# A change to a kernel

A Trainium2 kernel in raw Bass. Each change is traced through the code before it is run; then its result is given, and at the end why.

## The inputs

From the reference program:

~~~python
kernel_name = 'mk_hybrid_d1_jaxref_r8_848a8b'
~~~

The reference program's inputs, by name, type and shape:

~~~text
L0_attn_a_x: float32 [4, 512, 256]
L0_attn_a_Wq: float32 [256, 256]
L0_attn_a_bq: float32 [256]
L0_attn_a_Wk: float32 [64, 256]
L0_attn_a_bk: float32 [64]
L0_attn_a_Wv: float32 [64, 256]
L0_attn_a_bv: float32 [64]
L0_attn_a_Wo: float32 [256, 256]
L0_attn_a_bo: float32 [256]
L0_attn_b_Wq: float32 [256, 256]
L0_attn_b_Wk: float32 [256, 256]
L0_attn_b_Wv: float32 [256, 256]
L0_attn_b_Wo: float32 [256, 256]
L0_attn_b_lambda_q1: float32 [8]
L0_attn_b_lambda_k1: float32 [8]
L0_attn_b_lambda_q2: float32 [8]
L0_attn_b_lambda_k2: float32 [8]
L0_attn_b_subln_weight: float32 [16]
L0_ffn_Wg: float32 [16, 256]
L0_ffn_W1: float32 [16, 176, 256]
L0_ffn_W3: float32 [16, 176, 256]
L0_ffn_W2: float32 [16, 256, 176]
L0_ffn_Ws1: float32 [352, 256]
L0_ffn_Ws3: float32 [352, 256]
L0_ffn_Ws2: float32 [256, 352]
~~~

## The kernel

This version passes the check below. Parts that the changes do not touch are left out, as marked.

~~~python
from contextlib import ExitStack
import math
import numpy as np
import concourse.bass as bass
from concourse import mybir
F32 = mybir.dt.float32
BF16 = mybir.dt.bfloat16
I32 = mybir.dt.int32
ACT = mybir.ActivationFunctionType
ALU = mybir.AluOpType
X = mybir.AxisListType.X
ds = bass.ds
P = 128
B, T, E = 4, 512, 256
TB = T // P
NT = B * TB
CE = E // P
G = 8
# ... lines 19 to 34 left out
MASK = -3.0e38
# ... lines 36 to 38 left out
TOPK = 4
TH = NT // 2
SLOTS = 48
# ... lines 42 to 54 left out
def build(nc, ins, out):
    ctx = ExitStack()
    with ctx:
# ... lines 58 to 80 left out
        xg = arena[:, o_g:o_w].rearrange("p (q e) -> p q e", q=4)
        xgT = arena[:, o_w:o_w + 512].rearrange("p (a c t) -> p a c t", a=2, c=CE)
        hs = arena[:, o_w + 512:o_w + 1024].rearrange("p (a i) -> p a i", a=2)
        hsT = arena[:, o_w + 1024:o_w + 1536].rearrange("p (a c t) -> p a c t", a=2, c=2)
        yt = arena[:, o_w + 1536:o_w + 2560].rearrange("p (q e) -> p q e", q=4)
        gate = arena[:, o_w + 2560:o_w + 2560 + 2 * INTER].rearrange("p (a i) -> p a i", a=2)
        r16 = arena[:, o_w:o_w + 2048].rearrange("p (a t i j) -> p a t i j", a=2, t=TB, i=NE)
        arena2 = sb("arena2", [P, 2 * 16 * T // 2])
        qT = arena2[:, 0:16 * T // 2].bitcast(BF16).rearrange("p (r t) -> p r t", r=16)
        kT = arena2[:, 16 * T // 2:].bitcast(BF16).rearrange("p (r t) -> p r t", r=16)
        w2 = arena2[:, :].rearrange("p (c e d) -> p c e d", c=2, e=NE)
        scratch = sb("scratch", [P, 3 * 320 + G * TB * 34 + T])
        def part(start, width):
            return scratch[:, start:start + width]
        oT_sb = part(960, T)
        bm2 = sb("bm2", [P, 16, 4])
        nm = sb("nm", [P, 2, TB, 16])
        nr = sb("nr", [P, 2, TB, 16])
        ms = sb("ms", [P, TB, 2, 3, 8], BF16)
        mT = sb("mT", [48, T], BF16)
        rec = sb("rec", [P, 2, 16])
        otmp = sb("otmp", [P, 2, 16, 16])
        osq = sb("osq", [P, 2, TB, 32])
        ss = sb("ss", [P, NT, 16])
        lam = sb("lam", [P, 8])
        lamv = sb("lamv", [P, 4, D])
        coef = sb("coef", [P, 16])
        mv = sb("mv", [P, NT, 2])
        bst = sb("bst", [P, 2, 6])
        px_b = sb("px_b", [P, 3])
        rstd = sb("rstd", [P, NT])
        nw = sb("nw", [P, 4, NT])
        xn = sb("xn", [P, TB, E])
        xnT2 = sb("xnT2", [P, 2, CE, T])
        xnT = xnT2[:, 0]
        c_f = sb("c_f", [P, 128 + 16 + 256 + TH + SLOTS + TOPK])
        c_b = sb("c_b", [P, 128 + 256 + 256 + 256], BF16)
        wqkv = sb("wqkv", [P, CE, 768])
        wo = sb("wo", [P, CE, E])
        bv = sb("bv", [P, 64])
        bo = sb("bo", [P, E])
        gsub = sb("gsub", [P, 16])
        wg = sb("wg", [P, CE, NE])
        y_flat = y_sb[:, :, :].rearrange("p t e -> p (t e)")
        gathered = [arena[:, o_x:o_s].rearrange("p (n e) -> p n e", e=E), y_sb]
        sil = sb("sil", [P, 2, T])
        hw = sb("hw", [P, 2, T])
        sc = part(0, 2 * TH * NE).rearrange("p (a t e) -> p a t e", a=2, t=TH)
        sx = part(256, TH * NE).rearrange("p (t e) -> p t e", t=TH)
        rank = part(384, TH * NE).rearrange("p (t e) -> p t e", t=TH)
        slot = part(512, TH * NE).rearrange("p (t e) -> p t e", t=TH)
        before = part(640, (TH + 1) * NE).rearrange("p (t e) -> p t e", t=TH + 1)
        s1 = part(784, 3 * TH).rearrange("p (a t) -> p a t", a=3)
        gm = part(808, TH * 4).rearrange("p (t g) -> p t g", t=TH)
        g4 = part(840, 2 * TH * 16).rearrange("p (a t i j) -> p a t i j", a=2, t=TH, i=4)
        g1 = part(1096, 3 * TH * 4).rearrange("p (a t g) -> p a t g", a=3, t=TH)
        nt = part(1192, 4 * NE).rearrange("p (a e) -> p a e", a=4)
        slot_f = part(1256, TH * TOPK).rearrange("p (t k) -> p t k", t=TH)
        tile_f = part(1288, SLOTS)
        pick = part(1336, 2 * TH * TOPK * NE).rearrange("p (a t k e) -> p a t k e", a=2, t=TH, k=TOPK)
        taken = sb("taken", [P, TH, NE], BF16)
        slot_i = sb("slot_i", [P, NT, TOPK], I32)
        wk = sb("wk", [P, NT, TOPK])
        tile_e = sb("tile_e", [P, NJ], I32)
        zero = hw[:, 0, 0:E]
        x_slots = [nc.dram_tensor(f"x_slots{h}", (SLOTS * P, E), F32).ap() for h in range(2)]
        q_d = {s: nc.dram_tensor("q_" + s, (B, 2, 6, P, T), BF16).ap() for s in "ab"}
        k_d = {s: nc.dram_tensor("k_" + s, (B, BLOCKS[s] - 2, 3, P, T), BF16).ap() for s in "ab"}
        y_slots = [nc.dram_tensor(f"y_slots{h}", (SLOTS * P, E), F32).ap() for h in range(2)]
        pair_ps = ctx.enter_context(nc.psum_tensor("pair_ps", [P, RINGP, 2, 512], F32))
        st_ps = pair_ps[:, 0:2].rearrange("p r a c -> p r (a c)")
        s_ps = pair_ps[:, 2]
        o_ps = ctx.enter_context(nc.psum_tensor("o_ps", [P, 512], F32))
        t_ps = ctx.enter_context(nc.psum_tensor("t_ps", [P, 512], F32))
        t_bf = t_ps[:, :].bitcast(BF16)
        ident_f = c_f[:, 0:128]
        o = 128
        low4 = c_f[:, o:o + 16]
        low16 = c_f[:, o + 16:o + 272]
        steps = c_f[:, o + 272:o + 272 + TH]
        tiles_i = c_f[:, o + 272 + TH:o + 272 + TH + SLOTS]
        ranks_i = c_f[:, o + 272 + TH + SLOTS:o + 272 + TH + SLOTS + TOPK]
        ident_b = c_b[:, 0:128]
        mask_s = c_b[:, 128:384]
        mask_t = c_b[:, 384:640]
        upper = c_b[:, 640:768]
        ones = c_b[:, 768:896]
        def out_ps(t):
            return st_ps[:, t % 2, t // 2 % 2 * 512:t // 2 % 2 * 512 + E]
        def logits_ps(hf):
            return s_ps[:, hf, 256 * hf:256 * hf + TH * NE]
        S = {}
        def sm(name):
            if name not in S:
                S[name] = sem(name)
            return S[name]
        def hold(eng, name, value):
            eng.wait_ge(sm(name), value)
            eng.sem_inc(sm("passed"), 1)
        def fill_at(kind, n, u):
            return 10 * n + 2 * u + (1 if kind == "S" else 0)
        def pair_at(kind, n, u):
            return fill_at(kind, n, u) % RINGP
        def first_units(s, b, k):
            spread = (0, 2, 3, 5, 6, 8, 9, 10, 12)
            late = (0, 0, 0, 0, 0, 0, 2, 4, 6)
            phase = b - (2 if s == "a" else 1)
            if phase < 0:
                return range(0)
            if phase == 0:
                return range(late[k], late[k + 1])
            return range(12 * phase - 6 + spread[k], 12 * phase - 6 + spread[k + 1])
        def rest_units(s):
            return range(18 if s == "a" else 30, SPAIRS * LOOK)
        def ahead(s, n):
            return n if s == "b" else 0
        def kept(s, i, n):
            per = 48 if i % 2 == 0 else 16
            return per * (n + (B if s == "b" and i < 3 else 0))
        def past(f, n):
            return n if f == "h" else 0
        block = ctx.enter_context(nc.Block())
        x_d = ins["x"].rearrange("b (t p) e -> p (b t) e", p=P)
        out_d = out.rearrange("b (t p) e -> p (b t) e", p=P)
        def sp_attn_weights(sp, s):
            n = s + "_w"
            if s == "a":
                sp.dma_start(wo[:], ins["a_wo"].rearrange("(c p) n -> p c n", p=P)).then_inc(sm("a_wo"), 16)
                sp.dma_start(bo[:], ins["a_bo"].partition_broadcast(P)).then_inc(sm("a_wo"), 16)
            else:
                sp.dma_start(wqkv[:], ins["b_wqkv"].rearrange("(c p) n -> p c n", p=P)).then_inc(sm(n), 16)
                sp.dma_start(gsub[:], ins["b_g"].partition_broadcast(P)).then_inc(sm(n), 16)
                for j, l in enumerate(("lq1", "lk1", "lq2", "lk2")):
                    sp.dma_start(lamv[:, j, :], ins["b_" + l].partition_broadcast(P)).then_inc(sm(n), 16)
        def sp_move_maxima(sp, s, hp):
            sp.wait_ge(sm(s + "_m_evac"), hp + 1)
            h0 = 8 * (hp % 2)
            for par in range(2):
                r = 64 * par + KQ
                sp.dma_start(qT[r:r + 3, h0:h0 + 8, :], mT[24 * par:24 * par + 24, :]).then_inc(sm(s + "_m_rows"), 16)
        def sp_stacks(sp, s, m, name):
            b, g = m // G, m % G
            for par in range(2):
                lo, h0 = 64 * par, 8 * par + 2 * (g % 4)
                q = q_d[s][b, g // 4].rearrange("a (d h) t -> (a d) (h t)", h=16)
                sp.dma_start(qT[lo:lo + KQ, 2 * g:2 * g + 2, :].rearrange("p r t -> p (r t)"),
                             q[:, h0 * T:(h0 + 2) * T]).then_inc(sm(name), 16)
                if s == "b":
                    k, dst, w = k_d[s][b, g // 4], kT[lo:lo + KQ, 2 * g:2 * g + 2, :], 2
                else:
                    k, dst, w, h0 = k_d[s][b, 0], kT[lo:lo + KQ, g:g + 1, :], 1, 8 * par + g
                k = k.rearrange("a (d h) t -> (a d) (h t)", h=16)[:, h0 * T:(h0 + w) * T]
                dst = dst.rearrange("p r t -> p (r t)")
                for r, rows in ((0, 24), (24, 16), (40, 8)):
                    sp.dma_start(dst[r:r + rows], k[0:rows]).then_inc(sm(name), 16)
        def sp_store_parts(sp, s, b):
            n = BLOCKS[s]
            for i in range(n):
                sp.wait_ge(sm(s + "_lo"), n * b + i + 1)
                if i % 2 == 0:
                    q = q_d[s][b, i // 2].rearrange("a p t -> p a t")
                    for part, a, m in ((0, 0, 3), (1, 3, 2), (2, 5, 1)):
                        sp.dma_start(q[:, a:a + m], parts[:, i, part].unsqueeze(1).to_broadcast([P, m, T]))\
                            .then_inc(sm(f"kept{i}"), 16)
                else:
                    sp.dma_start(k_d[s][b, i // 2].rearrange("a p t -> p a t"), parts[:, i]).then_inc(sm(f"kept{i}"), 16)
        def sp_attn(sp, s):
            sp_store_parts(sp, s, 0)
# ... lines 249 to 266 left out
            for n in range(SLOT_N - G):
# ... lines 268 to 271 left out
                if s == "a":
                    h, i = n // 12, n % 12
                    sp.dma_start(x_slots[h][i * 4 * P:(i + 1) * 4 * P, :].rearrange("(a p) e -> p a e", p=P),
                                 zero.unsqueeze(1).to_broadcast([P, 4, E])).then_inc(sm("slots_clear"), 16)
# ... lines 276 to 312 left out
        def _(sp):
# ... lines 314 to 317 left out
            sp.dma_start(y_flat[:, 0:896], ins["c_b"]).then_inc(sm("to_cast"), 16)
# ... lines 319 to 348 left out
        def pool_m_split(pool, s, hp):
# ... lines 350 to 353 left out
            ch(pool.tensor_copy(ms[:, :, :, 0, :], m))
            ch(pool.tensor_tensor(rest, m, ms[:, :, :, 0, :], ALU.subtract))
            ch(pool.tensor_copy(ms[:, :, :, 1, :], rest))
            pool.tensor_tensor(ms[:, :, :, 2, :], rest, ms[:, :, :, 1, :], ALU.subtract).then_inc(sm(s + "_m_split"), 1)
        def pool_causal(pool, s, n, u):
# ... lines 359 to 362 left out
            elif u < 4:
# ... lines 364 to 437 left out
        def act_v(act, b, u):
            t = TB * b + u
            act.wait_ge(sm("b_v"), t + 1)
            ps = pair_ps[:, 0, u % 2, 0:256].rearrange("p (g h c) -> p g h c", g=G, h=2)
            act.activation(v_all[:, :, t, 0:16], ps[:, :, 0, :], ACT.Copy)
            act.activation(v_all[:, :, t, 17:33], ps[:, :, 1, :], ACT.Copy).then_inc(sm("b_v_done"), 1)
        def act_block(act, s, b, i):
            j = BLOCKS[s] * b + i
            act.wait_ge(sm(s + "_pj"), j + 1)
            ps = pair_ps[:, 0, i % 2]
            if s == "a":
                if b > 0:
                    act.wait_ge(sm("a_lo"), 3 * b - 2 + i)
                act.activation(px[:, i], ps, ACT.Identity, bias=px_b[:, i:i + 1]).then_inc(sm("a_px"), 1)
# ... lines 452 to 455 left out
            else:
                if b > 0:
                    act.wait_ge(sm(f"kept{i}"), kept(s, i, b))
                act.activation(parts[:, i, 0], ps, ACT.Copy).then_inc(sm("b_hi"), 1)
# ... lines 460 to 642 left out
        def dve_prologue(dve, s):
# ... lines 644 to 651 left out
            if s == "a":
                dve.wait_ge(sm("to_cast"), 16)
                dve.tensor_copy(c_b[:], y_flat[:, 0:896]).then_inc(sm("cast"), 1)
# ... lines 655 to 672 left out
        def dve_max(dve, s, m, u, at):
# ... lines 674 to 676 left out
            src = pair_ps[:, at]
# ... lines 678 to 680 left out
            elif u < 4:
# ... lines 682 to 701 left out
        def dve_norm(dve, s, n):
# ... lines 703 to 705 left out
            if s == "a":
                ch = Chain(dve, sm("norm_chain"), n)
                ch(dve.reciprocal(rec[:, 0, :], o3[:, :, D]))
                dve.tensor_tensor(y_sb[:, b * TB:(b + 1) * TB, 32 * g:32 * g + 32].rearrange("p t (h d) -> p t h d", d=D),
                                  o3[:, :, 0:D].rearrange("p (t h) d -> p t h d", t=TB),
                                  rec[:, 0, :].rearrange("p (t h) -> p t h", t=TB).unsqueeze(3).to_broadcast([P, TB, HG, D]),
                                  ALU.mult).then_inc(sm("a_norm_done"), 1)
            else:
# ... lines 714 to 716 left out
                dve.tensor_tensor(otmp[:, n % 2], o3[:, :, 0:16], rec[:, 1, :].unsqueeze(2).to_broadcast([P, 16, 16]),
# ... lines 718 to 741 left out
        def dve_out(dve, s):
# ... lines 743 to 749 left out
            def prepare(t):
                if s == "a":
                    ch(dve.tensor_tensor(x_sb[:, t, :], x_sb[:, t, :], bo[:], ALU.add))
                else:
                    y = y_sb[:, t, :].rearrange("p (h c) -> p h c", h=16)
                    ch(dve.tensor_tensor(y, y, ss[:, t, :].unsqueeze(2).to_broadcast([P, 16, 16]), ALU.mult))
                    dve.tensor_tensor(y, y, gsub[:].unsqueeze(1).to_broadcast([P, 16, 16]), ALU.mult)\
# ... lines 757 to 768 left out
        def dve_ffn(dve, f):
# ... lines 770 to 774 left out
            def scores(hf):
# ... lines 776 to 779 left out
                dve.tensor_tensor(sx[:], lg, s1[:, 0, :].unsqueeze(2).to_broadcast([P, TH, NE]), ALU.subtract)\
# ... lines 781 to 784 left out
                ch(dve.tensor_tensor(w, w, s1[:, 2, :].unsqueeze(2).to_broadcast([P, TH, NE]), ALU.mult))
                ch(dve.tensor_reduce(gm[:], w.rearrange("p t (g e) -> p t g e", g=4), X, ALU.max))
                gj = gm[:].unsqueeze(2).to_broadcast([P, TH, 4, 4])
                gi = gm[:].unsqueeze(3).to_broadcast([P, TH, 4, 4])
                l4 = low4.unsqueeze(1).to_broadcast([P, TH, 16])
# ... lines 790 to 798 left out
                ch(dve.tensor_tensor(sv, w.rearrange("p t (g e) -> p t g e", g=4),
                                     g1[:, 1].unsqueeze(3).to_broadcast([P, TH, 4, 4]), ALU.mult))
                ch(dve.tensor_tensor(sv, sv, g1[:, 2].unsqueeze(3).to_broadcast([P, TH, 4, 4]), ALU.add))
            def ranks(h):
                part = sx[:, TB * h:TB * h + TB, :]
                sj = part.unsqueeze(2).to_broadcast([P, TB, NE, NE])
                si = part.unsqueeze(3).to_broadcast([P, TB, NE, NE])
# ... lines 806 to 808 left out
                ch(dve.tensor_tensor(f1, f1, low16.unsqueeze(1).to_broadcast([P, TB, 256]), ALU.mult))
# ... lines 810 to 813 left out
            def slots(hf):
# ... lines 815 to 822 left out
                ch(dve.tensor_tensor(c8, before[:, TH, :].unsqueeze(2).to_broadcast([P, NE, TH]),
                                     steps.unsqueeze(1).to_broadcast([P, NE, TH]), ALU.is_gt))
                ch(dve.tensor_reduce(nt[:, 0, :], c8, X, ALU.add))
                c16 = flat[:, 0:NE * NE].rearrange("p (i j) -> p i j", i=NE)
                ch(dve.tensor_tensor(c16, low16.rearrange("p (i j) -> p i j", i=NE),
                                     nt[:, 0, :].unsqueeze(1).to_broadcast([P, NE, NE]), ALU.mult))
# ... lines 829 to 832 left out
                ch(dve.tensor_tensor(slot[:], slot[:], nt[:, 3, :].unsqueeze(1).to_broadcast([P, TH, NE]), ALU.add))
            def assign(hf):
                flat = r16.rearrange("p a t i j -> p (a t i j)")
                sh = [P, TH, TOPK, NE]
                ch(dve.tensor_tensor(pick[:, 0], rank[:].unsqueeze(2).to_broadcast(sh),
                                     ranks_i.unsqueeze(1).unsqueeze(3).to_broadcast(sh), ALU.is_equal))
                ch(dve.tensor_tensor(pick[:, 1], pick[:, 0], slot[:].unsqueeze(2).to_broadcast(sh), ALU.mult))
                ch(dve.tensor_reduce(slot_f[:], pick[:, 1], X, ALU.add))
                dve.tensor_copy(slot_i[:, hf * TH:hf * TH + TH, :], slot_f[:]).then_inc(sm("e_slots"), 1)
                ch(dve.tensor_tensor(pick[:, 0], pick[:, 0], sc[:, hf].unsqueeze(2).to_broadcast(sh), ALU.mult))
                ch(dve.tensor_reduce(wk[:, hf * TH:hf * TH + TH, :], pick[:, 0], X, ALU.add))
                c48 = flat[:, 0:SLOTS * NE].rearrange("p (j e) -> p j e", e=NE)
                ch(dve.tensor_tensor(c48, tiles_i.unsqueeze(2).to_broadcast([P, SLOTS, NE]),
                                     nt[:, 2, :].unsqueeze(1).to_broadcast([P, SLOTS, NE]), ALU.is_ge))
# ... lines 847 to 944 left out
        def pe_v(pe, s, b, u):
# ... lines 946 to 950 left out
            elif b > 0:
# ... lines 952 to 965 left out
        def pe_piece(pe, s, b, k):
            if k == 0:
                pe_turn(pe, s, b, 0)
                pe_turn(pe, s, b, 1)
            elif k <= 2:
                pe_v(pe, s, b, k - 1)
                pe_turn(pe, s, b, k + 1)
            elif k == 3:
                pe_v(pe, s, b, 2)
                pe_v(pe, s, b, 3)
            elif k - 4 < BLOCKS[s]:
                pe_block(pe, s, b, k - 4)
        def pe_first_scores(pe, s, i):
            m, u = i // SPAIRS, i % SPAIRS
            if u == 0:
                pe_stack_in(pe, s, m)
            if i >= 2:
                pe.wait_ge(sm(s + "_max_done"), i - 1)
            pe_scores(pe, s, m, u, 1 + i % 2)
            if i == 5 * SPAIRS - 1:
                pe.wait_ge(sm(s + "_xnT"), NT)
                pe_m_tr(pe, s, 0)
        def pe_stack_in(pe, s, m):
            pe.wait_ge(sm(f"in{m % 2}"), IN_DMAS * (m // 2 + 1 + ahead(s, SLOT_N // 2)))
        def pe_prologue(pe, s):
            for b in range(B):
                for k in range(8):
                    pe_piece(pe, s, b, k)
                    for i in first_units(s, b, k):
                        pe_first_scores(pe, s, i)
            for i in rest_units(s):
                pe_first_scores(pe, s, i)
        def q_of(g, h, n, a, b_):
            r = 64 * (h % 2)
            return qT[r:r + n, 2 * g + h // 2, a:b_]
        def k_of(s, g, h, n, a, b_):
            r = 64 * (h % 2)
            return kT[r:r + n, (2 * g + h // 2) if s == "b" else g, a:b_]
        def pe_unit(pe, s, n, u):
            g = n % G
            at = pair_at("T", n, u)
            at = pair_ps[:, at]
            for part in range(1 if u < 2 else 2):
                for bank in range(2):
                    ps = at[:, bank]
                    if u < 2:
                        h = 2 * u + bank
                        mm = pe.matmul(ps, k_of(s, g, h, KM, 0, P), q_of(g, h, KM, 0, T), start=True, stop=True,
                                       skip_group_check=True)
                    elif u < 4:
                        h = 2 * (u - 2) + bank
                        if part == 0:
                            mm = pe.matmul(ps[:, P:T], k_of(s, g, h, KM, P, 2 * P), q_of(g, h, KM, P, T), start=True,
                                           stop=False, skip_group_check=True)
                        else:
                            mm = pe.matmul(ps[:, 0:P], k_of(s, g, h, KM, 3 * P, 4 * P), q_of(g, h, KM, 3 * P, T),
                                           start=False, stop=True, skip_group_check=True)
                    else:
                        h = 2 * part + bank
                        mm = pe.matmul(ps[:, 256 * part:256 * part + 256], k_of(s, g, h, KM, 2 * P, 3 * P),
                                       q_of(g, h, KM, 2 * P, T), start=part == 0, stop=part == 1, skip_group_check=True)
            mm.then_inc(sm(s + "_st_done"), 1)
        def pe_scores(pe, s, m, u, at):
            g = m % G
            at = pair_ps[:, at]
            for part in range(1 if u < 2 else 2):
                for bank in range(2):
                    ps = at[:, bank]
                    if u < 2:
                        h = 2 * u + bank
                        pe.matmul(ps, q_of(g, h, KQ, 3 * P, T), k_of(s, g, h, KQ, 0, T), start=True, stop=False,
                                  skip_group_check=True)
                    elif u < 4:
                        h = 2 * (u - 2) + bank
                        if part == 0:
                            pe.matmul(ps[:, 0:3 * P], q_of(g, h, KQ, 2 * P, 3 * P), k_of(s, g, h, KQ, 0, 3 * P),
                                      start=True, stop=False, skip_group_check=True)
                        else:
                            pe.matmul(ps[:, 3 * P:T], q_of(g, h, KQ, 0, P), k_of(s, g, h, KQ, 0, P), start=False,
                                      stop=False, skip_group_check=True)
                    else:
# ... lines 1047 to 1063 stand in the diff
            for i in range(TB):
                mm = pe.transpose(t_bf[0:48, i * P:(i + 1) * P], ms[:, i].rearrange("p a c r -> p (a c r)"), ident_b)
            mm.then_inc(sm(s + "_m_tr"), 1)
        def pe_pv(pe, s, n, j, last=False):
            b, g = n // G, n % G
            vw = 9 if s == "a" else 17
            for h in range(HG):
                v0 = 0 if s == "a" else 17 * (h // 2)
                if j == 0:
                    U, a, c = 5 * n + h // 2, 512 * (h % 2), 512
                elif j == 1:
                    U, a, c = 5 * n + 2 + h // 2, 512 * (h % 2) + P, 384
                elif j == 3:
                    U, a, c = 5 * n + 2 + h // 2, 512 * (h % 2), P
                else:
                    U, a, c = 5 * n + 4, 512 * (h % 2) + 256 * (h // 2), 256
                mm = pe.matmul(o_ps[32 * h:32 * h + vw, T - c:T], v_all[:, g, TB * b + j, v0:v0 + vw],
                               p_ring[:, U % RING, a:a + c], start=j == 0, stop=last, tile_position=(0, 32 * h),
                               skip_group_check=True)
            return mm
        def pe_pair_free(pe, s, kind, n, u):
            i = fill_at(kind, n, u) - RINGP
            while i >= 10 * LAST_S and i % 2 == 1:
                i -= RINGP
            if i == -RINGP:
                pe.wait_ge(sm("a_px" if s == "a" else "b_rest"), B * BLOCKS[s])
            elif i < 0:
                pe.wait_ge(sm(s + "_max_done"), SPAIRS * LOOK + i + 1)
            elif i % 2 == 0:
                pe.wait_ge(sm(s + "_exp_done"), UNITS * (i // 10) + i % 10 // 2 + 1)
            else:
                pe.wait_ge(sm(s + "_max_done"), SPAIRS * (i // 10 + LOOK) + i % 10 // 2 + 1)
        def pe_o_turn(pe, s, n):
            pe.wait_ge(sm(s + "_ot_evac"), n + 1)
            if n > 0:
                pe.wait_ge(sm(s + "_norm_done"), n)
            for i in range(TB):
                mm = pe.transpose(t_ps[:, i * P:(i + 1) * P], oT_sb[:, i * P:(i + 1) * P], ident_f)
            mm.then_inc(sm(s + "_otr_done"), 1)
        def pe_first_pv(pe, s, n):
            if n == 0:
                pe.wait_ge(sm("o_init"), 1 + ahead(s, 1))
                pe.wait_ge(sm(s + "_ones"), 1)
                pe.wait_ge(sm(s + "_v_done"), NT)
            pe.wait_ge(sm(s + "_masked"), 5 * n + 2)
            pe_pv(pe, s, n, 0).then_inc(sm(s + "_p_free"), 2)
        def pe_late_pv(pe, s, n, u):
            if u == 0:
                pe.wait_ge(sm(s + "_masked"), 5 * n + 4)
                pe_pv(pe, s, n, 1)
                pe_pv(pe, s, n, 3).then_inc(sm(s + "_p_free"), 2)
            else:
                pe.wait_ge(sm(s + "_masked"), 5 * n + 5)
                pe_pv(pe, s, n, 2, last=True).then_inc(sm(s + "_p_free"), 1)
        def pe_slot(pe, s, n):
            m_now = n % 4 == 3 and n + 1 < SLOT_N
            if n % 4 == 0:
                pe.wait_ge(sm(s + "_m_rows"), M_DMAS * (n // 4 + 1))
            for u in range(UNITS):
                pe_pair_free(pe, s, "T", n, u)
                pe_unit(pe, s, n, u)
                if n < LAST_S:
                    if u == 0:
                        pe_stack_in(pe, s, n + LOOK)
                    pe_pair_free(pe, s, "S", n, u)
                    pe_scores(pe, s, n + LOOK, u, pair_at("S", n, u))
                if u == 0 and m_now:
                    pe.wait_ge(sm(s + "_norm_done"), n - 1)
                    pe_m_tr(pe, s, (n + 1) // 4)
                if u < 2 and n > 0:
                    pe_late_pv(pe, s, n - 1, u)
                if u == 2 and n > 0:
                    if m_now:
                        pe.wait_ge(sm(s + "_m_evac"), (n + 1) // 4 + 1)
                    pe_o_turn(pe, s, n - 1)
                if u == 3:
                    pe_first_pv(pe, s, n)
        def pe_attn(pe, s):
            pe_prologue(pe, s)
            for n in range(SLOT_N):
# ... lines 1144 to 1170 left out
        def pe_ffn(pe, f):
# ... lines 1172 to 1193 left out
            def counts(hf):
                pe.wait_ge(sm("e_taken"), hf + 1 + past(f, 2))
                a = taken[:].rearrange("p t e -> p (t e)")
                pe.matmul(s_ps[:, 1, 0:P], upper, a, start=True, stop=True, skip_group_check=True)
                pe.matmul(s_ps[:, 1, P:2 * P], ones, a, start=False, stop=True, skip_group_check=True)\
# ... lines 1199 to 1207 left out
            def shared_out(k):
# ... lines 1209 to 1212 left out
                for u in range(TB):
                    mm = pe.matmul((t_ps if u < 2 else o_ps)[:, (u % 2) * E:(u % 2) * E + E],
                                   hw[0:m, k % 2, u * P:(u + 1) * P], ws2[0:m, c, :],
                                   start=c == 0 and u % 2 == 0, stop=c == 2, skip_group_check=True)
# ... lines 1217 to 1222 left out
                    counts(1)
                shared_out(k)
                if k + 2 < 3 * B:
                    shared_in(k + 2)
            def turn_in(j, q):
                hold(pe, f"load{q % 4}", 4 * (j - q % 4) + 16 + past(f, 16 * NJ // 4))
                for c in range(CE):
                    mm = pe.transpose((t_ps if q % 2 == 0 else o_ps)[:, c * P:(c + 1) * P],
                                      xg[:, q % 4, c * P:(c + 1) * P], ident_f)
                mm.then_inc(sm("e_x_tr"), 1)
            def expert(j):
                return pe.value_load(tile_e[0:1, ds(j, 1)], min_val=0, max_val=NE - 1)
            def first_layer(j, q, e):
                pe.wait_ge(sm("e_x_ev"), j + 1 + past(f, NJ))
                for c in range(CE):
                    mm = pe.matmul(s_ps[:, q % 2, 0:2 * INTER], xgT[:, q % 2, c, :],
                                   w13[:, c, ds(e, 1), :].rearrange("p a i -> p (a i)"), start=c == 0, stop=c == CE - 1)
                mm.then_inc(sm("e_h1"), 1)
            def turn_inner(j, q):
                pe.wait_ge(sm("e_hs"), j + 1 + past(f, NJ))
                for c in range(2):
                    mm = pe.transpose(st_ps[:, q % 2, c * P:(c + 1) * P], hs[:, q % 2, c * P:(c + 1) * P], ident_f)
                mm.then_inc(sm("e_h_tr"), 1)
            def second_layer(j, q, e):
                pe.wait_ge(sm("e_hT_ev"), j + 1 + past(f, NJ))
                for c in range(2):
                    mm = pe.matmul(st_ps[:, q % 2, 512:512 + E], hsT[:, q % 2, c, :],
                                   w2[:, c, ds(e, 1), :].rearrange("p a d -> p (a d)"), start=c == 0, stop=c == 1)
                mm.then_inc(sm("e_y_mm"), 1)
            pe.wait_ge(sm(f + "_we"), 4 * 16)
            pe.wait_ge(sm("e_hs0"), 1 + past(f, 1))
            turn_in(0, 0)
            turn_in(1, 1)
            first_layer(0, 0, expert(0))
            with pe.Fori(0, NJ // 8 - 1) as i:
                e = [expert(8 * i), expert(8 * i + 1)]
                for q in range(8):
                    j = 8 * i + q
                    turn_in(j + 2, q + 2)
                    turn_inner(j, q)
                    first_layer(j + 1, q + 1, e[q + 1])
                    if q < 7:
                        e.append(expert(j + 2))
                    second_layer(j, q, e[q])
            e = [expert(NJ - 8), expert(NJ - 7)]
            for q in range(8):
                j = NJ - 8 + q
                if q < 6:
                    turn_in(j + 2, q + 2)
                turn_inner(j, q)
                if q < 7:
                    first_layer(j + 1, q + 1, e[q + 1])
                if q < 6:
                    e.append(expert(j + 2))
                second_layer(j, q, e[q])
        @block.tensor
        def _(pe):
            pe.wait_ge(sm("consts"), 16)
            pe.wait_ge(sm("a_w"), 64)
            pe.wait_ge(sm("cast"), 1)
            pe_attn(pe, "a")
            pe_out(pe, "a")
            pe_ffn(pe, "f")
            pe.wait_ge(sm("b_w"), 112)
            pe_attn(pe, "b")
            pe_out(pe, "b")
            pe_ffn(pe, "h")
def constants():
    pos = np.arange(T, dtype=np.float32) + np.float32(1)
    theta = (10000.0 ** (-2.0 * np.arange(D // 2) / D)).astype(np.float32)
    ang = (pos[:, None] * theta[None, :]).astype(np.float32)
    cos, sin = np.cos(ang).T, np.sin(ang).T
    rows = np.arange(P) // 16
    rot = np.concatenate([cos[rows % 4], np.where(rows[:, None] < 4, -sin[rows % 4], sin[rows % 4])], 1)
    i4, i16 = np.arange(4), np.arange(NE)
    c_f = np.concatenate([
        np.eye(P),
        np.tile((i4[None, :] < i4[:, None]).reshape(1, -1), (P, 1)),
        np.tile((i16[None, :] < i16[:, None]).reshape(1, -1), (P, 1)),
        np.tile(np.concatenate([np.arange(TH) * P, np.arange(SLOTS), np.arange(TOPK)])[None, :], (P, 1))], 1)\
        .astype(np.float32)
    r = np.arange(P)
    ms = np.where(r[None, :] > r[:, None], MASK, 0.0)
    mt = np.where(r[:, None] > r[None, :], MASK, 0.0)
    c_b = np.concatenate([np.eye(P), ms, ms, mt, mt, r[:, None] < r[None, :], np.ones((P, P))], 1).astype(np.float32)
    return {"c_f": c_f, "c_b": c_b, "rot": rot.astype(np.float32)}
def stack_rows(blk):
    d, par, gg, pr = np.meshgrid(np.arange(D), np.arange(2), np.arange(4), np.arange(PR), indexing="ij")
    return ((4 * (4 * blk + gg) + 2 * pr + par) * D + d).reshape(-1)
def shared_k_rows():
    d, par, g = np.meshgrid(np.arange(D), np.arange(2), np.arange(G), indexing="ij")
    return (g * D + d).reshape(-1)
def kernel(L0_attn_a_x, L0_attn_a_Wq, L0_attn_a_bq, L0_attn_a_Wk, L0_attn_a_bk, L0_attn_a_Wv, L0_attn_a_bv,
           L0_attn_a_Wo, L0_attn_a_bo, L0_attn_b_Wq, L0_attn_b_Wk, L0_attn_b_Wv, L0_attn_b_Wo, L0_attn_b_lambda_q1,
           L0_attn_b_lambda_k1, L0_attn_b_lambda_q2, L0_attn_b_lambda_k2, L0_attn_b_subln_weight, L0_ffn_Wg,
           L0_ffn_W1, L0_ffn_W3, L0_ffn_W2, L0_ffn_Ws1, L0_ffn_Ws3, L0_ffn_Ws2):
    import concourse.bacc as bacc
    from concourse.bass_utils import run_bass_kernel_spmd as run
    n = np.asarray
    arrays = {
        "x": n(L0_attn_a_x),
        "a_wqkv": np.concatenate([n(L0_attn_a_Wq)[stack_rows(0)].T, n(L0_attn_a_Wk)[shared_k_rows()].T,
                                  n(L0_attn_a_Wq)[stack_rows(1)].T, n(L0_attn_a_Wv).T], 1),
        "a_bqk": np.stack([n(L0_attn_a_bq)[stack_rows(0)], n(L0_attn_a_bk)[shared_k_rows()],
                           n(L0_attn_a_bq)[stack_rows(1)]], 1),
        "a_bv": n(L0_attn_a_bv),
        "a_wo": n(L0_attn_a_Wo).T, "a_bo": n(L0_attn_a_bo),
        "b_wqkv": np.concatenate([w[stack_rows(i)].T for i in range(2) for w in (n(L0_attn_b_Wq), n(L0_attn_b_Wk))]
                                 + [n(L0_attn_b_Wv).T], 1),
        "b_wo": n(L0_attn_b_Wo).T, "b_g": n(L0_attn_b_subln_weight),
        "b_lq1": n(L0_attn_b_lambda_q1), "b_lk1": n(L0_attn_b_lambda_k1),
        "b_lq2": n(L0_attn_b_lambda_q2), "b_lk2": n(L0_attn_b_lambda_k2),
        "wg": n(L0_ffn_Wg).T,
        "w13": np.concatenate([n(L0_ffn_W1).transpose(2, 0, 1), n(L0_ffn_W3).transpose(2, 0, 1)], 2),
        "w2": np.concatenate([n(L0_ffn_W2).transpose(0, 2, 1), np.zeros((NE, 2 * P - INTER, E), np.float32)], 1),
        "ws1": n(L0_ffn_Ws1).T, "ws3": n(L0_ffn_Ws3).T, "ws2": n(L0_ffn_Ws2).T,
    }
    arrays |= constants()
    arrays = {k: np.ascontiguousarray(v) for k, v in arrays.items()}
    nc = bacc.Bacc("TRN2", target_bir_lowering=False, num_devices=1)
    ins = {k: nc.dram_tensor("in_" + k, v.shape, mybir.dt.from_np(v.dtype), kind="ExternalInput").ap()
           for k, v in arrays.items()}
    out = nc.dram_tensor("out_0", (B, T, E), F32, kind="ExternalOutput").ap()
    build(nc, ins, out)
    r = run(nc, [{"in_" + k: v for k, v in arrays.items()}], core_ids=[0])
    return r.results[0]["out_0"]
~~~

## The check

Each version is built for the chip and then run in the instruction-level simulator with its race detector on. The run must end, and the outputs must be finite and agree with the reference within bounds. A version can fail by a data race, a semaphore race, a deadlock, NaN or inf, wrong values, a read of memory that it has not written, or a refusal by the build. The simulator fills memory that was never written with NaN and refuses most reads of bytes that still belong to an earlier tile.

## Change 1, to the kernel above

~~~diff
--- before.py
+++ after.py
@@ -1047,17 +1047,18 @@
                         h = 2 * part + bank
                         pe.matmul(ps[:, 256 * part:256 * part + 256], q_of(g, h, KQ, P, 2 * P),
                                   k_of(s, g, h, KQ, 0, 2 * P), start=part == 0, stop=False, skip_group_check=True)
-            for bank in range(2):
-                ps = at[:, bank]
+            for rows, bank in ((0, 0), (1, 1), (1, 0), (0, 1)):
+                lo, ps = 64 * rows, at[:, bank]
                 if u < 2:
-                    mm = pe.matmul(ps[:, 3 * P:T], ident_b, mask_s[:, 0:P], start=False, stop=True,
-                                   skip_group_check=True)
+                    blocks = ps[:, 3 * P:T].unsqueeze(1)
                 elif u < 4:
-                    mm = pe.matmul(ps[:, 2 * P:T], ident_b, mask_s, start=False, stop=True, skip_group_check=True)
+                    blocks = ps[:, 2 * P:T].rearrange("p (j c) -> p j c", j=2)
                 else:
-                    mm = pe.matmul(ps.rearrange("p (j c) -> p j c", j=2)[:, :, P:2 * P], ident_b,
-                                   mask_s.rearrange("p (j c) -> p j c", j=2), start=False, stop=True,
-                                   skip_group_check=True)
+                    blocks = ps.rearrange("p (j c) -> p j c", j=2)[:, :, P:2 * P]
+                n = 1 if u < 2 else 2
+                mm = pe.matmul(blocks[:, :, lo:lo + 64], mask_t[lo:lo + 64, 0:P],
+                               ident_b[lo:lo + 64, lo:lo + 64].unsqueeze(1).to_broadcast([64, n, 64]), start=False,
+                               stop=True, skip_group_check=True)
             mm.then_inc(sm(s + "_s_done"), 1)
         def pe_m_tr(pe, s, hp):
             hold(pe, s + "_m_split", hp + 1)
~~~

### Trace

1. The diff has one hunk, in `pe_scores`.
   - The two full-height mask matmuls per unit (`ident_b` stationary, `mask_s` moving) become four matmuls of 64 contraction rows, in the order (rows, bank) = (0,0), (1,1), (1,0), (0,1).
   - `blocks` is a [128, n, 128] view of the masked PSUM columns: n = 1 for `u < 2`, otherwise 2.
   - The stationary operand is `mask_t[lo:lo + 64, 0:P]`. The moving operand is a 64×64 piece of `ident_b`, repeated n times.
   - The `_s_done` increment stays on the last `mm`, which is now (0,1). No wait is added or removed.

2. Values. A matmul gives `lhsT.T @ rhs`, so out[i, j, c] = sum over k of mask_t[lo+k, i] · ident[lo+k, lo+c] = mask_t[lo+c, i].
   - The constants have `mt = np.where(r[:, None] > r[None, :], MASK, 0.0)`, so this is MASK where lo+c > i.
   - The old form gave mask_s[i, lo+c], and `ms` is MASK where lo+c > i. The two agree.
   - Samples: lo = 0, c = 5, i = 4 gives MASK, and i = 5 gives 0. lo = 64, c = 0, i = 63 gives MASK, and i = 64 gives 0.
   - Each output column meets exactly one 1 in the identity, so no sum of two MASK terms can overflow. The other products are zeros, because MASK is finite in bf16.

3. Source columns. `c_b` is built as eye (128), ms, ms, mt, mt, upper, ones. The views are `mask_t = c_b[:, 384:640]` and `ident_b = c_b[:, 0:128]`. Columns 384:512 are the first `mt`. Before any attention the tensor engine runs `pe.wait_ge(sm("cast"), 1)`, and that increment is on the `tensor_copy` that writes all of `c_b`. The new read is of written bytes.

4. Coverage, unit by unit.
   - u = 0: columns 384:512. Per bank, lo = 0 covers 384:448 and lo = 64 covers 448:512.
   - u = 2: `ps[:, 2 * P:T]` is split into blocks 256:384 and 384:512. lo = 0 writes 256:320 and 384:448; lo = 64 writes 320:384 and 448:512.
   - u = 4: the view has blocks 128:256 and 384:512, as before the change, and lo halves each.
   - Bank 0 gets rows 0 and rows 1; bank 1 gets rows 1 and rows 0. Each masked column is added to exactly once.

5. Do the additions accumulate rather than overwrite? All four have `start=False`. The score matmuls have written every masked column after the `start=True` that opened the bank: 0:512 for u < 2, 0:384 and 384:512 for u < 4, and two halves of 256 for u = 4. The Trainium skill's PSUM page says a matmul without the first flag adds where the written bit is set. A second matmul after a `stop=True` in the same bank is harmless too: the last flag has no observable effect, and `skip_group_check=True` is passed. `counts` already uses that form, with `stop=True` followed by `start=False` in one bank.

6. Operand legality.
   - lhsT is [64, 128], rhs is [64, n, 64] and the output is [128, n, 64], so at most 128 columns in one bank.
   - Both inputs start at partition 0 or 64, the starts that `q_of` and `k_of` already use through `r = 64 * (h % 2)`. Sixty-four rows from 64 end at 128.
   - The zero step is a middle free dimension of a read, and dim 0 still steps one row.
   - With n = 1 the broadcast changes nothing.
   - The local `n` shadows no parameter of `pe_scores(pe, s, m, u, at)`, and nothing later in it needs another `n`.

7. Can two row tiles write one bank at the same time? The skill's PSUM page warns that different row tiles must not access one bank together. Until now the scores kept bank equal to row tile (h % 2 = bank), and the mask used all rows. Now (1,0) writes bank 0 from rows 64–127, after (0,0) and the scores wrote it from rows 0–63.
   - The TensorE page states that matmuls start and finish in program order.
   - (0,0) starts, then (1,1), on another row tile and another bank. (1,0) needs the same rows as (1,1), so it streams only after (1,1) has streamed.
   - (0,0) began no later than (1,1) and has the same length, 64 columns for u = 0 or 128 for u = 2. Its last column therefore precedes the first column of (1,0).
   - (0,1) starts after (1,0) starts, hence after (1,1) has streamed out of bank 1. It runs beside (1,0), on bank 0.

8. The entry to the mask needs the same test. For u = 0 the scores are rows 0/bank 0 and rows 64/bank 1, 512 columns each. (0,0) follows the first on its own rows, and (1,1) follows the second on its own rows. By the time (1,0) runs, both score streams are over. For u = 2 and u = 4 each part is again a pair of equal lengths. Whether the detector instead treats two row tiles in one bank as unordered whatever the queue order cannot be settled from the code. That doubt remains.

9. Leaving the mask. After (0,1), `pe_slot` goes to `pe_unit` on another ring pair, or to transposes and PV matmuls on `t_ps` and `o_ps`. `pe_first_scores` alternates pairs 1 and 2 through `1 + i % 2`. No following matmul meets this pair before its `_max_done` wait.

10. Is one increment on (0,1) enough when (1,0) is on other rows? Completion is in program order, and the skill calls a single increment on the last tile sound. `pe_unit` already relies on it: for u = 0 the h = 0 matmul on rows 0–50 and the h = 1 matmul on rows 64–114 share one `_st_done`. The count per unit is still one, so the waits of `dve_max` see the same numbers.

11. Weighing. Values, coverage, written bits, operand shapes and semaphore counts all close. The riskiest new access is (1,0), adding into bank 0 from the other row tile. It is closed by the order `((0, 0), (1, 1), (1, 0), (0, 1))`, which puts an equally long matmul on its own rows in front of it. The remaining danger is a bank conflict reported across row tiles. A pass is the likelier forecast.

Verdict before the run: it passes the check (chance of passing: 68 in 100).

### Result

The version failed with a data race.

~~~text
PsumBankConflict: PSUM bank conflict (core 0): PE WRITE(pair_ps) and the earlier PE WRITE(pair_ps) both use PSUM bank 2, partitions 0-31, and nothing orders them: the earlier instruction is PE instruction #67 and engine PE is only synchronized with PE instructions through #60. PSUM collision: two Tensor Engine matmuls from different row tiles (stationary operands at SBUF partitions 0 and 64, tiling mode 64x128) write the same PSUM bank quadrant (partitions 0-127 and 0-127) without ordering. The PE array runs different row tiles of one tiling mode concurrently; on trn2 this is NRT error 1004 (PSUM_COLLISION) at 4 or more fp32 columns per matmul and silently wrong sums at 1-2 columns.
Prior Instruction I-8131 :  PE Matmult out=[dt.float32@pair_ps_set+1408:[[3072, 128], [1, 64]]] in=[dt.bfloat16@c_b_set:[[896, 64], [1, 64]], dt.bfloat16@c_b_set+384:[[896, 64], [1, 128]]] start_tensor_calc=False stop_tensor_calc=True tile_size=(64, 128) tile_position=(0, 0) 
Current Instruction I-8133 :  PE Matmult out=[dt.float32@pair_ps_set+1472:[[3072, 128], [1, 64]]] in=[dt.bfloat16@c_b_set+57408:[[896, 64], [1, 64]], dt.bfloat16@c_b_set+57728:[[896, 64], [1, 128]]] start_tensor_calc=False stop_tensor_calc=True tile_size=(64, 128) tile_position=(64, 0) 
~~~

## Trying a fix

Step 7 took queue order and equal lengths as enough to order two row tiles in one bank; the message rejects that. PE #67 (I-8131, tile_position (0, 0)) writes pair_ps+1408, which is 1024 + 384: pair 1, bank 0, hence PSUM bank 2. I-8133, at (64, 0), writes +1472, the next 64 columns of that bank, and PE is synchronized only through #60. The change's `(1, 0)` entry, with `lo = 64 * rows` choosing both output columns and operand partitions, sets this off; `(0, 1)` repeats it in bank 1. The scores keep bank equal to `h % 2`, the row tile. A repair must supply both column halves from the bank's own row tile. Separate windows of `c_b` hold the needed masks, whereas a semaphore wait would only add synchronization.

~~~diff
--- before.py
+++ after.py
@@ -1048,6 +1048,7 @@
                         pe.matmul(ps[:, 256 * part:256 * part + 256], q_of(g, h, KQ, P, 2 * P),
                                   k_of(s, g, h, KQ, 0, 2 * P), start=part == 0, stop=False, skip_group_check=True)
-            for rows, bank in ((0, 0), (1, 1), (1, 0), (0, 1)):
-                lo, ps = 64 * rows, at[:, bank]
+            for lo, bank in ((0, 0), (0, 1), (64, 0), (64, 1)):
+                r, ps = 64 * bank, at[:, bank]
+                w = (384, 576)[bank] - lo
                 if u < 2:
                     blocks = ps[:, 3 * P:T].unsqueeze(1)
@@ -1057,6 +1058,6 @@
                     blocks = ps.rearrange("p (j c) -> p j c", j=2)[:, :, P:2 * P]
                 n = 1 if u < 2 else 2
-                mm = pe.matmul(blocks[:, :, lo:lo + 64], mask_t[lo:lo + 64, 0:P],
-                               ident_b[lo:lo + 64, lo:lo + 64].unsqueeze(1).to_broadcast([64, n, 64]), start=False,
+                mm = pe.matmul(blocks[:, :, lo:lo + 64], c_b[r:r + 64, w:w + P],
+                               ident_b[r:r + 64, r:r + 64].unsqueeze(1).to_broadcast([64, n, 64]), start=False,
                                stop=True, skip_group_check=True)
             mm.then_inc(sm(s + "_s_done"), 1)
~~~

Bank 0 now uses only rows 0-63, bank 1 only rows 64-127, matching the scores. Bank 0 takes columns 384:512 and 320:448: `mt`, then all-MASK `ms` beside `mt`. Bank 1 takes 576:704 and 512:640: the diagonal of `mt` beside zeros of `upper`, then `mt`. Each gives MASK exactly where lo+c > i. Counts stay unchanged. The new risk is a wrong window, or `_s_done` covering two row tiles, which `_st_done` already does. Chance of passing: 92 in 100.

The patched version passed the check.

The run confirms that the check accepts each bank's mask from the row tile of its scores; the patched version was not run on a chip. The patch cures the fault, adds no wait and keeps four matmuls of 64 rows. The "must" in the text before the patch is too strong: a wait on the completion of the other row tile's writes to the bank would also have ordered them. It gives up the crossed order, and its windows now depend on the column order of `c_b`: 320:448 spans `ms` and `mt`, and 576:704 spans `mt` and `upper`. No other printed place needs the same mend.

## Why change 1 failed

The deciding rule is in the message and on the Trainium skill's PSUM page: different row tiles may not write one bank at once, even at disjoint columns, and software must synchronise them. Before change 1 the mask matmuls contracted all 128 rows, and the scores kept bank equal to row tile.

The PSUM page reports error 1004 on chips for such writes at 4 or more columns. Whether this sequence, with an equally long matmul between, really overlaps on a chip was not run.

The trace in hindsight. Step 7 went wrong. It named the exact pair and quoted the rule, then closed it with "Its last column therefore precedes the first column of (1,0)". That is an order inferred from stream lengths. Matmuls start and complete in program order, yet row tiles run concurrently, and the printed loop has no wait. Reading `lo, ps = 64 * rows, at[:, bank]` against the scores' fixed pairing of bank and row tile was enough to show it.

Step 8 repeats the argument for the row-0 scores against (1,0), likely a conflict of the same kind, though the message does not name it. Step 8 admitted doubt about the detector. Step 11 kept a reported conflict as the remaining danger, yet still called the (1,0) access closed by the order. The mask values, coverage and accumulation in steps 2 to 5 recount correctly. The patched version changes the windows of `c_b` but keeps those values and that coverage.

To carry over. When a full-height matmul is split into row tiles, list for every PSUM bank quadrant which row tiles write it. Two different row tiles of one tiling mode that write it with no synchronisation between them are a conflict even at disjoint columns, and equal stream lengths or queue order should not be counted as that synchronisation.
